# A change to a kernel

A Trainium2 kernel in raw Bass. Each change is traced through the code before it is run; then its result is given, and at the end why.

## The inputs

From the reference program:

~~~python
kernel_name = 'mk_prb_d2_jaxref_r8_c255a3'
~~~

The reference program's inputs, by name, type and shape:

~~~text
L0_attn_hidden_states: float32 [2, 1024, 256]
L0_attn_Wq: float32 [256, 256]
L0_attn_Wk: float32 [256, 256]
L0_attn_Wv: float32 [256, 256]
L0_attn_Wo: float32 [256, 256]
L0_attn_bank_weights: float32 [16, 4]
L0_attn_memories: float32 [4, 16, 16, 16]
L0_attn_memory_norms: float32 [4, 16, 16]
L0_ffn_w_gating: float32 [2, 256, 1024]
L0_ffn_w_linear: float32 [1024, 256]
L1_attn_wq: float32 [256, 3072]
L1_attn_wkv_a: float32 [256, 128]
L1_attn_wkv_b: float32 [64, 4096]
L1_attn_wo: float32 [2048, 256]
L1_attn_kv_norm_w: float32 [64]
L1_ffn_W_router: float32 [256, 8]
L1_ffn_W_gate: float32 [256, 688]
L1_ffn_W_up: float32 [256, 688]
L1_ffn_W_down: float32 [688, 256]
L1_ffn_sA_gate: float32 [256, 8]
L1_ffn_sB_gate: float32 [8, 688]
L1_ffn_sA_up: float32 [256, 8]
L1_ffn_sB_up: float32 [8, 688]
L1_ffn_sA_down: float32 [688, 8]
L1_ffn_sB_down: float32 [8, 256]
L1_ffn_A_gate: float32 [8, 256, 8]
L1_ffn_B_gate: float32 [8, 8, 688]
L1_ffn_A_up: float32 [8, 256, 8]
L1_ffn_B_up: float32 [8, 8, 688]
L1_ffn_A_down: float32 [8, 688, 8]
L1_ffn_B_down: float32 [8, 8, 256]
L1_ffn_expert_bias: float32 [8]
~~~

## The kernel

This version passes the check below. Parts that the changes do not touch are left out, as marked.

~~~python
import concourse.bass as bass
from concourse import mybir
from contextlib import ExitStack
B, T, D = 2, 1024, 256
H0, D0, NB = 16, 16, 4
HID = 1024
H, NOPE, ROPE, VD, KVR = 16, 128, 64, 128, 64
E, RANK, DFF = 8, 8, 688
CH = 512
NC = T // CH
TPC = CH // 128
KD = D // 128
FM = [(m * 128, min(128, DFF - m * 128)) for m in range((DFF + 127) // 128)]
NM = len(FM)
FULL, REST = FM[-1]
UP = FULL + 64
GUP = UP + DFF
SCALE = (NOPE + ROPE) ** -0.5
LN_EPS, MEM_EPS, RMS_EPS = 1e-5, 1e-6, 1e-6
# ... lines 20 to 26 left out
C_BLK = C_TRI + 64
C_COS = C_BLK + 64
C_SIN = C_COS + 8 * 64
C_END = C_SIN + 8 * 64
def fused_two_layers(nc, x_in, const_in, wq0_in, wo0_in, mem_in, mnorm_in, mrow_in, bw_in, bwself_in,
# ... lines 32 to 36 left out
    with ctx:
        def sb(name, shape, dt=fp32):
            return ctx.enter_context(nc.sbuf_tensor(name, shape, dt))
        def sem(name):
            return ctx.enter_context(nc.semaphore(name))
        xg = sb("xg", [128, NC, TPC, D])
        const = sb("const", [128, C_END])
        ident = const[:, C_ID:C_ID + 128]
        sel = const[:, C_SEL:C_TRI].rearrange("p (j c) -> p j c", j=8)
        tri = const[:, C_TRI:C_BLK].rearrange("p (e f) -> p e f", e=E)
        blk = const[:, C_BLK:C_COS]
        cos = const[:, C_COS:C_SIN].rearrange("p (t r) -> p t r", t=8)
        sin = const[:, C_SIN:C_END].rearrange("p (t r) -> p t r", t=8)
# ... lines 50 to 56 stand in the diff
        mrow = sb("mrow", [64, D0])
        bw = sb("bw", [64, NB])
        bwself = sb("bwself", [64, 1])
        bankw = sb("bankw", [128, 1])
        bsm = sb("bsm", [64, 16])
        wg8 = sb("wg8", [128, KD, 2, HID], fp8)
# ... lines 63 to 71 left out
        GUH = sb("GUH", [128, KD, GUP], bf16)
# ... lines 73 to 87 left out
        XH = sb("XH", [128, KD, CH], bf16)
        XL = sb("XL", [128, KD, CH], bf16)
# ... lines 90 to 99 left out
        ARENA = 27904
        arena = sb("arena", [128, ARENA])
# ... lines 102 to 109 left out
        cut = Cut()
# ... lines 111 to 119 left out
        cut = Cut()
        QTH = cut.take(H * CH // 2, bf16).rearrange("p (h n) -> p h n", h=H)
        QTL = cut.take(H * CH // 2, bf16).rearrange("p (h n) -> p h n", h=H)
# ... lines 123 to 129 left out
        ctok = cut.take(TPC * 128).rearrange("p (t c) -> p t c", t=TPC)
        cut = Cut()
# ... lines 132 to 137 stand in the diff
        rlow = cut.take(CH // 4, bf16)
        r_wg = arena[:, cut.at:cut.at + 2 * KD * HID].rearrange("p (k g d) -> p k g d", k=KD, g=2)
        gcp = cut.take(4 * CH, bf16).rearrange("p (b g n) -> p b g n", b=4, g=2)
        ucp = cut.take(4 * CH, bf16).rearrange("p (b g n) -> p b g n", b=4, g=2)
# ... lines 142 to 147 left out
        xq8 = cut.take(KD * CH // 4, fp8).rearrange("p (k n) -> p k n", k=KD)
        l0_low = cut.at
        xn = cut.take(TPC * D).rearrange("p (t d) -> p t d", t=TPC)
        xnT = cut.take(KD * CH).rearrange("p (k n) -> p k n", k=KD)
        r_wqT = cut.take(H * D).rearrange("p (h d) -> p h d", h=H)
        cut = Cut()
# ... lines 154 to 181 left out
        ps = ctx.enter_context(nc.psum_tensor("ps", [128, 8, 512], fp32))
# ... lines 183 to 185 left out
            return ps[:, bank:bank + 2, :].rearrange("p b (t d) -> p (b t) d", t=2)
        loads = ["ident", "const", "small", "wq0", "l0", "wg", "wl", "lora", "gu", "wd", "tail", "kva", "wq", "late"]
# ... lines 188 to 193 stand in the diff
        prep_lo = sem("prep_lo")
        prep_small = sem("prep_small")
        prep_link = sem("prep_link")
        wq_hi = sem("wq_hi")
        wq_lo = sem("wq_lo")
        wqr_hi = sem("wqr_hi")
        g_hi = sem("g_hi")
        g_lo = sem("g_lo")
        prep_dve = sem("prep_dve")
        prep_act = sem("prep_act")
# ... lines 204 to 210 stand in the diff
        z_ready zw_ready z2T_ready z2h_ready z2l_ready y2_ready y2_added
        qp_ready qn_ready qc_ready qr_ready qrope_parts qt_ready qth_ready qtl_ready
        rough_ready max_ready nm_ready maxd_ready maxm_ready st_ready ph_ready pl_ready pv_done
        cv_ready linv_ready ctok_ready ct_ready cth_ready ctl_ready
        o_ready out_added""".split()
        S = {n: sem(n) for n in names}
        stored = sem("stored")
# ... lines 218 to 234 left out
        def score_bank(c, u):
            return 2 + u % RING if c else (2, 4, 5)[u]
        def weight_buffer(c, par, u):
            return u % RING if c else 3 * par + u
        def turned_bank(c, pair):
            final = isinstance(pair, int) and pair == H // 2 - 1
            return (3 if final else 7) if c else (2 if final else 3)
        GU, WD, WQ, G = 0, 4, 4 + NM // 2, 8 + NM // 2
        def prep_bank(i):
            if i < WD:
                return ps[:, 0:2, :].rearrange("p b n -> p (b n)")
# ... lines 246 to 252 left out
        def projection_columns(g):
            return [(slice(0, DFF), slice(0, DFF))] if g == 0 else \
# ... lines 255 to 260 stand in the diff
            return i // TPC, i % TPC
# ... lines 262 to 266 left out
        def _(sp):
            def load(dst, src, name):
                sp.dma_start(dst, src).then_inc(ld[name], 16)
            def x_rows(b, c):
                return x_in[b, row(c), :].rearrange("(t p) d -> p t d", p=128)
            def out_rows(b, c):
# ... lines 273 to 279 stand in the diff
            load(r_lora[0:72, :], lora_in, "lora")
            load(r_gu.rearrange("p k g n -> p k (g n)"), wgu_in.rearrange("(k p) g n -> p k (g n)", p=128), "gu")
            load(r_wd[:, 0:NM - 1, :], wd_in[0:(NM - 1) * 128, :].rearrange("(m p) n -> p m n", p=128), "wd")
# ... lines 283 to 298 left out
            for b in range(B):
                for c in range(NC):
                    sp.wait_ge(S["out_added"], (b * NC + c + 1) * TPC)
# ... lines 302 to 307 left out
        def _(pool):
# ... lines 309 to 319 left out
            def split_small():
# ... lines 321 to 326 left out
                pool.wait_ge(ld["tail"], 80)
# ... lines 328 to 330 left out
                for high, low, full in pairs:
                    nc.gpsimd.tensor_tensor(low, full, high, ALU.subtract).then_inc(prep_small, 1)
            def prep_low(i):
                pool.wait_ge(prep_hi, i + 1)
                if i < WD:
                    k, g = i // 2, i % 2
                    for dst, src_cols in projection_columns(g):
                        last = nc.gpsimd.tensor_tensor(GUL[:, k, dst], r_gu[:, k, g, src_cols], GUH[:, k, dst],
                                                       ALU.subtract)
                    last.then_inc(prep_lo, 1)
                else:
# ... lines 342 to 348 stand in the diff
            for n in range(B * NC):
# ... lines 350 to 353 left out
                NJ = TPC * (c + 1)
                def jn(h, j):
                    return b * (3 * TPC * H) + c * (TPC * H) + h * NJ + j
                def diagonal_max(h, par):
# ... lines 358 to 360 left out
                    else:
                        pool.wait_ge(S["max_ready"], jn(h, NJ - 1) + 1)
# ... lines 363 to 421 left out
        def _(act):
            def load(dst, src, name):
                act.dma_start(dst, src).then_inc(ld[name], 16)
# ... lines 425 to 433 left out
            def prep_high(i):
                if i < WQ:
                    act.wait_ge(prep_sum, i + 1)
                if i < WD:
                    k, g = i // 2, i % 2
                    for dst, src_cols in projection_columns(g):
                        ins = nc.scalar.copy(GUH[:, k, dst], r_gu[:, k, g, src_cols])
                    ins.then_inc(prep_hi, 1)
# ... lines 442 to 454 left out
                else:
                    j = i - G
                    act.wait_ge(prep_mm, i + 1)
                    nc.scalar.copy(GH[:, 2 * j:2 * j + 2, :], prep_bank(i).rearrange("p (h d) -> p h d", h=2)) \
                        .then_inc(g_hi, 1)
# ... lines 460 to 481 stand in the diff
                    nc.scalar.activation(inner[:, q % 2], gcp[:, q], ACT.Square).then_inc(S["sq_ready"], 1)
                def tanh(q):
                    i = n * 4 + q
                    act.wait_ge(S["inner_ready"], i + 1)
                    if q >= 2:
                        act.wait_ge(S["act8_ready"], i - 1)
                    nc.scalar.activation(tanhg[:, q % 2], inner[:, q % 2], ACT.Tanh).then_inc(S["tanh_ready"], 1)
                def prep(*units):
                    if n == 0:
                        for i in units:
                            prep_high(i)
                copies(0)
                copies(1)
                prep(GU)
                tanh(0)
                prep(GU + 1)
                tanh(1)
                prep(GU + 2)
                copies(2)
                prep(GU + 3)
                act.wait_ge(S["comb_done"], 8 * n + 8)
                nc.scalar.copy(combT, ps[:, 6:8, :]).then_inc(S["combT_ready"], 1)
                copies(3)
                prep(WD, WD + 1)
                tanh(2)
                tanh(3)
                prep(WD + 2, WQ, WQ + 1)
                for g in range(2):
                    act.wait_ge(S["y0_ready"], 2 * n + g + 1)
                    nc.scalar.copy(fb[:, 2 * g:2 * g + 2], ps[:, 4 + g, :].rearrange("p (t d) -> p t d", t=2)) \
                        .then_inc(S["fb_ready"], 1)
# ... lines 513 to 519 stand in the diff
                act.wait_ge(S["kvc_ready"], n + 1)
                nc.scalar.copy(kvs, ps[:, 6, :].rearrange("p (t c) -> p t c", t=TPC)).then_inc(S["kvs_ready"], 1)
                act.wait_ge(S["xawT_ready"], n + 1)
                nc.scalar.copy(ZH, ps[:, 7, :]).then_inc(S["zh_ready"], 1)
# ... lines 524 to 530 left out
                def hidden_high(m):
                    w = rows_of(m)
                    act.wait_ge(S["hf_ready"], n * NM + m + 1)
                    nc.scalar.copy(HH[0:w, m], hf[0:w, m % 2]).then_inc(S["hh_ready"], 1)
# ... lines 535 to 537 left out
                nc.scalar.copy(KTH[:, row(c)], ps[:, 7, :]).then_inc(S["kth_ready"], 1)
# ... lines 539 to 567 left out
                NJ = TPC * (c + 1)
                def jn(h, j):
                    return b * (3 * TPC * H) + c * (TPC * H) + h * NJ + j
                NU = len(UNITS[c])
                def exps(h, par, u):
# ... lines 573 to 579 left out
                    nc.scalar.activation(s, s, ACT.Exp).then_inc(S["ph_ready"], 1)
                def copy_context(h, par):
# ... lines 582 to 584 left out
                    nc.scalar.copy(cv[:, :, 0:65], context_bank(par)[:, :, 0:65]).then_inc(S["cv_ready"], 1)
                def context_high(pair):
                    act.wait_ge(S["ct_ready"], n * (H // 2) + pair + 1)
                    nc.scalar.copy(QTH[:, pair, :] if isinstance(pair, int) else
                                   QTH[:, bass.ds(pair, 1), :].rearrange("p a n -> p (a n)"),
                                   ps[:, turned_bank(c, pair), :]).then_inc(S["cth_ready"], 1)
                def step(h, par, pair=None, first=False):
                    for u in range(NU):
                        if c and u == 3 and not first:
                            copy_context(h - 1, 1 - par)
                        if pair is not None and u == (7 if c else 1):
                            context_high(pair)
# ... lines 597 to 604 left out
                with act.Fori(1 if c else 2, H // 2 - 1) as hp:
                    step(hp * 2, 0, pair=hp - 1 if c else hp - 2)
                    step(hp * 2 + 1, 1)
                step(H - 2, 0, pair=H // 2 - 2 if c else H // 2 - 3)
# ... lines 609 to 623 stand in the diff
            count = [0]
            def own(ins):
                count[0] += 1
                ins.then_inc(prep_dve, 1)
                dve.wait_ge(prep_dve, count[0])
            k_link = [0]
            def linked(ins):
                k_link[0] += 1
                ins.then_inc(link, 1)
                dve.wait_ge(link, k_link[0])
            def row_stats(n):
                c = n % NC
                halves = [range(2 * g, 2 * g + 2) for g in range(2)]
                for g, ts in enumerate(halves):
                    for t in ts:
                        ins = v.bn_stats(stats[:, t, :], xg[:, c, t, :])
                    if g:
                        linked(ins)
                for ts in halves:
                    for t in ts:
                        ins = v.bn_aggr(mv[:, t, :], stats[:, t, :])
# ... lines 645 to 647 left out
                    v.tensor_scalar(ve[:, s], mv[:, s, 1], LN_EPS, None, ALU.add).then_inc(S["var_ready"], 1)
            def normalise_rows(n, l):
                i, c = 2 * n + l, n % NC
                for g in range(2):
                    dve.wait_ge(S["rstd_ready"], 2 * i + g + 1)
                    for t in (2 * g, 2 * g + 1):
                        ins = v.tensor_scalar(xn[:, t, :], xg[:, c, t, :], mv[:, t, 0:1], rstd[:, t:t + 1],
                                              ALU.subtract, ALU.mult)
                    ins.then_inc(S["xn_ready"], 1)
            def prep_add(i):
                dve.wait_ge(prep_mm, i + 1)
                if i < WD:
# ... lines 660 to 662 left out
                    ins = v.scalar_tensor_tensor(r_gu[:, k, g, :], prep_bank(i)[:, 0:DFF], 1.0 / RANK, r_gu[:, k, g, :],
                                                 ALU.mult, ALU.add)
                else:
                    if i == WD:
                        dve.wait_ge(ld["wd"], 32)
                    for a, (m, w) in enumerate(wd_blocks(i - WD)):
                        ins = v.scalar_tensor_tensor(r_wd[0:w, m, :], prep_bank(i)[0:w, a * D:a * D + D],
# ... lines 670 to 682 left out
            def output_weights_low(j):
                dve.wait_ge(g_hi, j + 1)
                v.tensor_tensor(GL[:, 2 * j:2 * j + 2, :], prep_bank(G + j).rearrange("p (h d) -> p h d", h=2),
                                GH[:, 2 * j:2 * j + 2, :], ALU.subtract).then_inc(g_lo, 1)
# ... lines 687 to 689 left out
            dve.wait_ge(ld["small"], 48)
# ... lines 691 to 694 left out
            def add_output(n, t):
                dve.wait_ge(S["o_ready"], n * TPC + t + 1)
# ... lines 697 to 703 stand in the diff
                c = n % NC
                def prep(*units):
                    if prev is None:
                        for i in units:
                            prep_add(i)
                if prev is None:
                    normalise_rows(n, 0)
                    v.tensor_copy(identb[:, :], ident)
                    v.tensor_copy(maskb[:, :], const[:, C_MASK:C_MASK + 128])
                    dve.wait_ge(prep_act, 2)
# ... lines 714 to 738 stand in the diff
                    linked(v.tensor_tensor(t, t, gcp[:, q], ALU.mult))
                    linked(v.tensor_scalar(t, t, GELU_C, None, ALU.mult))
                    linked(v.tensor_tensor(t, t, gcp[:, q], ALU.add))
                    v.tensor_scalar(t, t, GELU_S, None, ALU.mult).then_inc(S["inner_ready"], 1)
                def gelu_outer(*qs):
                    def step_of(ins):
                        k_link[0] += 1
                        ins.then_inc(link, 1)
# ... lines 747 to 759 left out
                def weigh(j):
                    i = n * 8 + j
                    dve.wait_ge(S["rbc_ready"], i + 1)
                    if j >= 4:
                        dve.wait_ge(S["comb_done"], i - 3)
# ... lines 765 to 783 stand in the diff
                    weigh(j)
                prep(GU + 3)
# ... lines 786 to 801 left out
                for g in range(2):
                    add_feed_forward(g)
                    ts = range(2 * g, 2 * g + 2)
                    for t in ts:
                        ins = v.bn_stats(stats[:, t, :], xg[:, c, t, :])
                    linked(ins)
                    for t in ts:
                        ins = v.bn_aggr(mv[:, t, :], stats[:, t, :])
                    linked(ins)
                    s = slice(2 * g, 2 * g + 2)
                    v.tensor_scalar(ve[:, s], mv[:, s, 1], LN_EPS, None, ALU.add).then_inc(S["var_ready"], 1)
# ... lines 813 to 816 left out
                if prev is None:
                    query_weights_low(2)
                    query_weights_low(3)
                    dve.wait_ge(ld["kva"], 48)
            def last_block_weights():
                dve.wait_ge(pads_set, 9)
                dve.wait_ge(ld["tail"], 80)
                for g in range(2):
                    r, at = slice(64 * g, 64 * g + 64), slice(64 * g, 64 * g + REST)
                    linked(v.tensor_copy(BRH[r, at], r_bgu[r, FULL:DFF]))
                    v.tensor_tensor(BRL[r, at], r_bgu[r, FULL:DFF], BRH[r, at], ALU.subtract).then_inc(prep_small, 1)
                v.tensor_copy(ADH[64:64 + REST, NM - 1, :], r_ad[0:REST, NM - 1, :]).then_inc(prep_small, 1)
                v.tensor_copy(BDH[64:128, :], r_bd[0:64, :]).then_inc(prep_small, 1)
            def layer1(n):
                b, c = n // NC, n % NC
# ... lines 832 to 838 stand in the diff
                        .then_inc(S["xsplit_ready"], 1)
                dve.wait_ge(S["th_ready"], n + 1)
                linked(v.tensor_scalar(th, th, 1.0, 0.5, ALU.add, ALU.mult))
# ... lines 842 to 856 left out
                for g in range(2):
                    a = token_major_all(4)[:, :, E + 64 * g:E + 64 * g + 64]
                    ins = v.tensor_tensor(xaw[:, :, 64 * g:64 * g + 64].rearrange("p t (e r) -> p t e r", e=E),
# ... lines 860 to 938 left out
                NJ = TPC * (c + 1)
                def jn(h, j):
                    return b * (3 * TPC * H) + c * (TPC * H) + h * NJ + j
                def units(j):
                    return (0, 1) if j == 0 else (j + 1,) if j + 1 < NJ else ()
                def row_max(h, par, j):
                    t, half = rough_tile(c, j)
                    w = (t + 1) * 128 if half == c else 512
                    at = t * (c + 1) + half
                    dve.wait_ge(S["rough_ready"], jn(h, j) + 1)
                    bank = j % 2 + (4 if isinstance(h, int) and h == 0 else 0)
                    v.tensor_reduce(pm[:, par, at:at + 1], ps[:, bank, 0:w], AX.X, ALU.max, negate=True) \
                        .then_inc(S["max_ready"], 1)
                def join_max(h, par):
                    two = pm[:, par, :].rearrange("p (t a) -> p t a", a=2)
                    dve.wait_ge(S["max_ready"], jn(h, NJ - 1) + 1)
# ... lines 955 to 961 left out
                def invert(h):
                    dve.wait_ge(S["cv_ready"], n * H + h + 1)
                    v.reciprocal(linv[:, :], cv[:, :, 64]).then_inc(S["linv_ready"], 1)
                def context_low(pair):
                    dve.wait_ge(S["cth_ready"], n * (H // 2) + pair + 1)
                    at = (lambda q: q[:, pair, :]) if isinstance(pair, int) else \
                        (lambda q: q[:, bass.ds(pair, 1), :].rearrange("p a n -> p (a n)"))
                    v.tensor_tensor(at(QTL), ps[:, turned_bank(c, pair), :], at(QTH), ALU.subtract).then_inc(S["ctl_ready"], 1)
                def step(h, par, pair=None, first=False, last=False):
                    for u in range(NU):
                        if not last:
                            for j in units(u):
# ... lines 974 to 988 left out
                def next_stats(i):
                    xr = xg[:, (n + 1) % NC]
                    if i == 0:
                        dve.wait_ge(x_loaded[(n + 1) % NC], ((n + 1) // NC) * 16 + 16)
                    if i < TPC:
                        ins = v.bn_stats(stats[:, i, :], xr[:, i, :])
                        if i == TPC - 1:
                            linked(ins)
                    elif i == TPC:
                        for t in range(TPC):
                            ins = v.bn_aggr(mv[:, t, :], stats[:, t, :])
# ... lines 1000 to 1003 left out
                            v.tensor_scalar(ve[:, s], mv[:, s, 1], LN_EPS, None, ALU.add).then_inc(S["var_ready"], 1)
# ... lines 1005 to 1023 left out
                step(H - 2, 0, pair=None if c else H // 2 - 3)
                step(H - 1, 1, pair=H // 2 - 2 if c else None, last=True)
                p_low(H - 1, 1, NU - 1)
# ... lines 1027 to 1039 stand in the diff
        def _(pe):
            mm = nc.tensor.matmul
            def prep_product(i):
                if i < WD:
                    k, g = i // 2, i % 2
                    if i == GU:
                        pe.wait_ge(ld["lora"], 16)
                        pe.wait_ge(prep_dve, 6)
# ... lines 1048 to 1059 left out
                elif i < G:
                    k, hh = (i - WQ) // 2, (i - WQ) % 2
                    if i < WQ + 2:
                        pe.wait_ge(prep_sum, i - 1)
                        pe.wait_ge(ld["wq"], 32)
# ... lines 1065 to 1070 left out
                else:
                    j = i - G
                    if j == 0:
                        pe.wait_ge(ld["late"], 48)
# ... lines 1075 to 1082 left out
            def split3(ps_out, pairs, start=True, stop=True):
                for i, ((lh, ll), (rh, rl_)) in enumerate(pairs):
                    mm(ps_out, lh, rh, start=start and i == 0, stop=False)
# ... lines 1086 to 1106 stand in the diff
                                                  for h in range(half * H // 4, (half + 1) * H // 4)],
                              start=half == 0, stop=half == 1)
                if half:
                    last.then_inc(S["o_ready"], 1)
            def stay_awake(bank, count):
# ... lines 1112 to 1118 stand in the diff
                            output_half(prev, i)
                def prep(*units):
                    if prev is None:
                        for i in units:
                            prep_product(i)
                def normaliser():
# ... lines 1125 to 1148 stand in the diff
                        pe.wait_ge(S["sn_ready"], n * 8 + 8)
                    for g in range(2):
# ... lines 1151 to 1172 stand in the diff
                        pe.wait_ge(S["sn_ready"], n * 8 + j - 3)
                    for r in range(2):
# ... lines 1175 to 1184 left out
                pe.wait_ge(S["up_copied"], n * 4 + 2)
# ... lines 1186 to 1226 left out
            def layer1(n):
                b, c = n // NC, n % NC
                transposes(2 * n + 1)
                if n == 0:
                    pe.wait_ge(ld["kva"], 48)
                    pe.wait_ge(wq_lo, 4)
                    pe.wait_ge(prep_lo, WQ)
# ... lines 1234 to 1240 stand in the diff
                last.then_inc(S["ra_ready"], 1)
                for t in range(TPC):
                    if t % 2 == 0:
                        pe.wait_ge(S["xsplit_ready"], 2 * n + 1 + t // 2)
# ... lines 1245 to 1248 left out
                def gate_up(m, sides=(0, 1)):
# ... lines 1250 to 1257 left out
                    for g in sides:
                        at = m0 + g * (UP + REST)
# ... lines 1260 to 1360 left out
                def jn(h, j):
                    return b * (3 * TPC * H) + c * (TPC * H) + h * NJ + j
# ... lines 1363 to 1401 left out
                def less_max(h, par, u):
# ... lines 1403 to 1406 left out
                    for k, (j, t0, at) in enumerate(UNITS[c][u]):
                        end = k == len(UNITS[c][u]) - 1
                        if joined(c, j):
                            last = mm(ps[:, score_bank(c, u), at:at + 128], maxm[:, par, t0, :], identb[:, :],
                                      start=False, stop=end and t0 == TPC - 1)
                            t0, at = t0 + 1, at + 128
# ... lines 1413 to 1416 left out
                def values(h, par, u, turned=None):
                    if u == 0 and not (isinstance(h, int) and h < 2):
                        pe.wait_ge(S["cv_ready"], n * H + h - 1)
                    if c and u == 0 and turned is not None:
                        pe.wait_ge(S["ctl_ready"], n * (H // 2) + turned)
# ... lines 1422 to 1431 left out
                def turn_context(pair):
                    pe.wait_ge(S["ctok_ready"], n * H + pair * 2 + 2)
                    if not isinstance(pair, int) or pair:
                        pe.wait_ge(S["ctl_ready"], n * (H // 2) + pair)
                    for t in range(TPC):
                        last = nc.tensor.transpose(ps[:, turned_bank(c, pair), t * 128:t * 128 + 128], ctok[:, t, :],
                                                   ident)
                    last.then_inc(S["ct_ready"], 1)
                def step(h, par, pair=None, turned=None, first=False, last=False):
                    for u in range(NU):
# ... lines 1442 to 1474 left out
                step(H - 2, 0, pair=H // 2 - 2 if c else H // 2 - 3)
                step(H - 1, 1, turned=H // 2 - 1, last=True)
                if not c:
# ... lines 1478 to 1500 stand in the diff
    k = np.zeros((128, C_END), np.float32)
# ... lines 1502 to 1523 left out
def kernel(**inputs):
# ... lines 1525 to 1530 left out
    mnorm = np.zeros((128, KD, NB, H0), np.float32)
# ... lines 1532 to 1537 left out
    bank = i["L0_attn_bank_weights"]
# ... lines 1539 to 1576 left out
    ins, args = {}, []
    for name, a in arrays.items():
        a = np.ascontiguousarray(a)
        ins[name + "_dram"] = a
        args.append(nc.dram_tensor(name + "_dram", a.shape, mybir.dt.from_np(a.dtype), kind="ExternalInput").ap())
    args.append(nc.dram_tensor("out_dram", (B, T, D), mybir.dt.float32, kind="ExternalOutput").ap())
# ... lines 1583 to 1585 left out
~~~

## The check

Each version is built for the chip and then run in the instruction-level simulator with its race detector on. The run must end, and the outputs must be finite and agree with the reference within bounds. A version can fail by a data race, a semaphore race, a deadlock, NaN or inf, wrong values, a read of memory that it has not written, or a refusal by the build. The simulator fills memory that was never written with NaN and refuses most reads of bytes that still belong to an earlier tile. The race detector takes semaphore waits and drains, with what follows from them, as order. Queue order serves between TensorE's matmuls and transposes, except in the row-tile case below; on another engine it does not order a compute instruction's write after an earlier compute instruction's read, whatever the distance. It also counts as data races, when nothing orders them, two engines on one PSUM bank and 32-partition quadrant, reads included; two matmuls from different row tiles of one tiling mode into one bank and quadrant; and two Pool instructions in which different Q7 cores both read or both write the same 16 partitions, the cores being counted from each operand's start partition. A wait on an engine's compute instruction covers its earlier compute instructions. Most reads of SBUF or PSUM bytes last written under another tensor's name are refused, padding included.

## Change 1, to the kernel above

~~~diff
--- before.py
+++ after.py
@@ -50,7 +50,8 @@
         identb = sb("identb", [128, 128], bf16)
         maskb = sb("maskb", [128, 128], bf16)
         selb = sb("selb", [128, 2, 8, 128], bf16)
-        wq0 = sb("wq0", [128, KD, D])
+        wq0H = sb("wq0H", [128, KD, D], bf16)
+        wq0L = sb("wq0L", [128, KD, D], bf16)
         wo0 = sb("wo0", [128, KD, D])
         mem = sb("mem", [128, 8, 128])
         mnorm = sb("mnorm", [128, KD, 64])
@@ -132,6 +133,7 @@
         cut.at = H * CH
         ex = cut.take(KD * CH).rearrange("p (k n) -> p k n", k=KD)
         sig = cut.take(KD * CH).rearrange("p (k n) -> p k n", k=KD)
+        r_wq0 = arena[:, cut.at:cut.at + KD * D].rearrange("p (k d) -> p k d", k=KD)
         sn = cut.take(4 * CH).rearrange("p (b n) -> p b n", b=4)
         rnorm = cut.take(CH // 2)
         rhigh = cut.take(CH // 4, bf16)
@@ -188,6 +190,8 @@
         ld = {n: sem("loaded_" + n) for n in loads}
         x_loaded = [sem(f"x_loaded{c}") for c in range(NC)]
         sums_ready = sem("sums_ready")
+        wq0_split = sem("wq0_split")
+        gates_quantised = sem("gates_quantised")
         prep_mm = sem("prep_mm")
         prep_sum = sem("prep_sum")
         prep_hi = sem("prep_hi")
@@ -204,7 +208,7 @@
         half_set = sem("half_set")
         pads_set = sem("pads_set")
         link = sem("dve_link")
-        names = """var_ready rstd_ready xn_ready xT_ready xnT_ready xq8_ready xsplit_ready q_ready e_ready sig_ready
+        names = """var_ready rstd_ready xn_ready xT_ready xnT_ready xhigh_ready xlow_ready xq8_ready xsplit_ready q_ready norm_read e_ready sig_ready
         gu_ready gate_copied up_copied sq_ready inner_ready tanh_ready act8_ready norm_ready r_ready rbc_ready sn_ready comb_done
         combT_ready y0_ready y1_ready fb_ready ra_ready th_ready kvc_ready kvs_ready kss_ready knr_ready ktok_ready
         kT_ready kth_ready ktl_ready xaw_ready xawT_ready zh_ready zl_ready m_ready tt_ready hf_ready hh_ready hs_ready
@@ -255,6 +259,10 @@
                 [(slice(UP + REST, GUP), slice(0, FULL)), (slice(UP, UP + REST), slice(FULL, DFF))]
         def output_bank(n, t):
             return (0, 1, 4, 5)[t] if n == B * NC - 1 else t % 2
+        def turned_rows(i, g):
+            return ps[:, (6 if i % 2 else 0) + g, :].rearrange("p (k n) -> p k n", k=KD)
+        def up_bank(q):
+            return 4 if q else 6
         def token_half(g):
             return slice(g * CH // 2, (g + 1) * CH // 2)
         def query_step(i):
@@ -273,7 +281,7 @@
                 return out[b, row(c), :].rearrange("(t p) d -> p t d", p=128)
             load(const[:, 0:C_SEL], const_in[:, 0:C_SEL], "ident")
             sp.dma_start(xg[:, 0], x_rows(0, 0)).then_inc(x_loaded[0], 16)
-            load(wq0[:, :, :], wq0_in.rearrange("(k p) n -> p k n", p=128), "wq0")
+            load(r_wq0, wq0_in.rearrange("(k p) n -> p k n", p=128), "wq0")
             load(mem[:, :, :], mem_in, "l0")
             load(r_wg.rearrange("p k g n -> p k (g n)"), wg_in.rearrange("(k p) g n -> p k (g n)", p=128), "wg")
             load(r_wl, wl_in.rearrange("(k p) n -> p k n", p=128), "wl")
@@ -342,7 +350,11 @@
                     for m, w in wd_blocks(i - WD):
                         last = nc.gpsimd.tensor_tensor(WDL[0:w, m, :], r_wd[0:w, m, :], WDH[0:w, m, :], ALU.subtract)
                     last.then_inc(prep_lo, 1)
+            pool.wait_ge(ld["wq0"], 16)
+            nc.gpsimd.tensor_copy(wq0H[:, :, :], r_wq0).then_inc(wq0_split, 1)
             row_scales(0, 0)
+            pool.wait_ge(wq0_split, 1)
+            nc.gpsimd.tensor_tensor(wq0L[:, :, :], r_wq0, wq0H[:, :, :], ALU.subtract).then_inc(wq0_split, 1)
             split_small()
             for i in range(WQ):
                 prep_low(i)
@@ -460,22 +472,27 @@
             def rope_high(k):
                 act.wait_ge(ld["late"], 48)
                 nc.scalar.activation(WQH[:, k, :, 64:128], r_wqr[:, k], ACT.Copy, scale=SCALE).then_inc(wqr_hi, 1)
-            def copy_turned(i):
+            def rows_high(n):
                 for g in range(2):
-                    act.wait_ge(S["xT_ready"], 2 * i + g + 1)
-                    nc.scalar.copy(xnT[:, :, token_half(g)], ps[:, 6 + g, :].rearrange("p (k n) -> p k n", k=KD)) \
-                        .then_inc(S["xnT_ready"], 1)
-            def layer0(n):
+                    act.wait_ge(S["xT_ready"], 4 * n + g + 1)
+                    nc.scalar.copy(XH[:, :, token_half(g)], turned_rows(2 * n, g)).then_inc(S["xhigh_ready"], 1)
+            def copy_turned(n):
+                for g in range(2):
+                    act.wait_ge(S["xT_ready"], 4 * n + 3 + g)
+                    nc.scalar.copy(xnT[:, :, token_half(g)], turned_rows(2 * n + 1, g)).then_inc(S["xnT_ready"], 1)
+            def layer0(n, last_context=None):
                 if n == 0:
-                    copy_turned(0)
+                    rows_high(0)
                 for g in range(KD):
                     act.wait_ge(S["q_ready"], KD * n + g + 1)
-                    nc.scalar.activation(ex[:, g], ps[:, 6 + g, :], ACT.Exp).then_inc(S["e_ready"], 1)
+                    nc.scalar.activation(ex[:, g], ps[:, 4 + g, :], ACT.Exp).then_inc(S["e_ready"], 1)
+                if last_context:
+                    last_context()
                 def copies(q):
                     i = n * 4 + q
                     act.wait_ge(S["gu_ready"], i + 1)
                     nc.scalar.copy(gcp[:, q], ps[:, 2:4, :]).then_inc(S["gate_copied"], 1)
-                    nc.scalar.copy(ucp[:, q], ps[:, 4:6, :]).then_inc(S["up_copied"], 1)
+                    nc.scalar.copy(ucp[:, q], ps[:, up_bank(q):up_bank(q) + 2, :]).then_inc(S["up_copied"], 1)
                     act.wait_ge(S["gate_copied"], i + 1)
                     if q >= 2:
                         act.wait_ge(S["tanh_ready"], i - 1)
@@ -513,7 +530,7 @@
                 prep(WQ + 2, WQ + 3)
             def layer1(n):
                 b, c = n // NC, n % NC
-                copy_turned(2 * n + 1)
+                copy_turned(n)
                 act.wait_ge(S["ra_ready"], n + 1)
                 nc.scalar.activation(th, token_major_all(4)[:, :, 0:E], ACT.Tanh, scale=0.5) \
                     .then_inc(S["th_ready"], 1)
@@ -609,15 +626,17 @@
                 step(H - 1, 1)
                 if not c:
                     context_high(H // 2 - 2)
+                if n + 1 < B * NC:
+                    rows_high(n + 1)
                 copy_context(H - 1, 1)
-                if n + 1 < B * NC:
-                    copy_turned(2 * n + 2)
-                context_high(H // 2 - 1)
+                return lambda: context_high(H // 2 - 1)
             layer0(0)
             for n in range(B * NC):
-                layer1(n)
+                last_context = layer1(n)
                 if n + 1 < B * NC:
-                    layer0(n + 1)
+                    layer0(n + 1, last_context)
+                else:
+                    last_context()
         @block.vector
         def _(dve):
             v = nc.vector
@@ -697,7 +716,16 @@
                 v.tensor_tensor(xg[:, n % NC, t], xg[:, n % NC, t], ps[:, output_bank(n, t), 0:D],
                                 ALU.add) \
                     .then_inc(S["out_added"], 1)
-            def layer0(n, prev):
+            def rows_low(n):
+                for g in range(2):
+                    dve.wait_ge(S["xhigh_ready"], 2 * n + g + 1)
+                    v.tensor_tensor(XL[:, :, token_half(g)], turned_rows(2 * n, g), XH[:, :, token_half(g)],
+                                    ALU.subtract).then_inc(S["xlow_ready"], 1)
+            def rows_quantised(n):
+                for g in range(2):
+                    ins = v.tensor_copy(xq8[:, :, token_half(g)], turned_rows(2 * n, g), saturate=True)
+                ins.then_inc(S["xq8_ready"], 1)
+            def layer0(n, prev, last_context=None):
                 def output(t):
                     if prev is not None:
                         add_output(prev, t)
@@ -714,25 +742,24 @@
                     own(v.tensor_reduce(bsm[:, 2:3], bsm[:, 4:8], AX.X, ALU.add))
                     own(v.reciprocal(bsm[:, 3:4], bsm[:, 2:3]))
                     own(v.tensor_tensor(bsm[:, 9:10], bsm[:, 8:9], bsm[:, 3:4], ALU.mult))
+                    rows_low(n)
+                rows_quantised(n)
+                for g in range(KD):
+                    dve.wait_ge(S["e_ready"], KD * n + g + 1)
+                    linked(v.tensor_scalar(ex[:, g], ex[:, g], 1.0, None, ALU.min))
+                    ins = v.scalar_tensor_tensor(sig[:, g], ps[:, 4 + g, :], 1.0, ex[:, g], ALU.add, ALU.max)
+                ins.then_inc(S["sig_ready"], 1)
+                if prev is not None:
+                    last_context()
+                if prev is None:
+                    dve.wait_ge(ld["wg"], 16)
+                    v.tensor_copy(wg8[:, :, :, :], r_wg, saturate=True).then_inc(gates_quantised, 1)
                     dve.wait_ge(sums_ready, 1)
                     own(v.tensor_scalar(bankw[0:64, :], ps[0:64, 0, 0:1], MEM_EPS, bsm[:, 9:10], ALU.is_ge, ALU.mult))
                     v.tensor_copy(bankw[64:128, :], bankw[0:64, :])
                     dve.wait_ge(ld["const"], 16)
                     for r in range(2):
                         v.tensor_copy(selb[64 * r:64 * r + 64, r, :, :], sel[64 * r:64 * r + 64])
-                else:
-                    dve.wait_ge(S["xnT_ready"], 4 * n + 2)
-                    v.tensor_copy(xq8, xnT, saturate=True).then_inc(S["xq8_ready"], 1)
-                for g in range(KD):
-                    dve.wait_ge(S["e_ready"], KD * n + g + 1)
-                    linked(v.tensor_scalar(ex[:, g], ex[:, g], 1.0, None, ALU.min))
-                    ins = v.scalar_tensor_tensor(sig[:, g], ps[:, 6 + g, :], 1.0, ex[:, g], ALU.add, ALU.max)
-                ins.then_inc(S["sig_ready"], 1)
-                if prev is None:
-                    dve.wait_ge(ld["wg"], 16)
-                    v.tensor_copy(wg8[:, :, :, :], r_wg, saturate=True)
-                    dve.wait_ge(S["xnT_ready"], 2)
-                    v.tensor_copy(xq8, xnT, saturate=True).then_inc(S["xq8_ready"], 1)
                 def gelu_inner(q):
                     dve.wait_ge(S["sq_ready"], n * 4 + q + 1)
                     t = inner[:, q % 2]
@@ -765,19 +792,21 @@
                     v.tensor_tensor(sn[:, j % 4], sig[:, j // 4], ps[:, 2 + j % 4, :], ALU.mult) \
                         .then_inc(S["sn_ready"], 1)
                 dve.wait_ge(S["norm_ready"], n + 1)
-                linked(v.tensor_scalar(rnorm, ps[:, 6, 0:CH // 2], MEM_EPS, None, ALU.max))
+                v.tensor_scalar(rnorm, ps[:, 4, 0:CH // 2], MEM_EPS, None, ALU.max).then_inc(S["norm_read"], 1)
+                dve.wait_ge(S["norm_read"], n + 1)
                 linked(v.reciprocal(rnorm, rnorm))
                 linked(v.tensor_scalar(rhigh, rnorm, bankw[:, :], None, ALU.mult))
                 v.scalar_tensor_tensor(rlow, rnorm, bankw[:, :], rhigh, ALU.mult, ALU.subtract) \
                     .then_inc(S["r_ready"], 1)
+                prep(GU)
+                gelu_inner(0)
+                prep(GU + 1)
+                for j in range(4):
+                    weigh(j)
+                prep(GU + 2)
                 if prev is None:
                     dve.wait_ge(ld["wl"], 16)
                     v.tensor_copy(wl8[:, :, :], r_wl, saturate=True)
-                gelu_inner(0)
-                prep(GU, GU + 1)
-                for j in range(4):
-                    weigh(j)
-                prep(GU + 2)
                 output(0)
                 gelu_inner(1)
                 for j in range(4, 8):
@@ -832,7 +861,7 @@
                 if n == 0:
                     last_block_weights()
                 for g in range(2):
-                    dve.wait_ge(S["xnT_ready"], 4 * n + 3 + g)
+                    dve.wait_ge(S["xnT_ready"], 2 * n + 1 + g)
                     ts = token_half(g)
                     linked(v.tensor_copy(XH[:, :, ts], xnT[:, :, ts]))
                     v.tensor_tensor(XL[:, :, ts], xnT[:, :, ts], XH[:, :, ts], ALU.subtract) \
@@ -1027,13 +1056,17 @@
                 if not c:
                     invert(H - 2)
                     context_low(H // 2 - 2)
+                if n + 1 < B * NC:
+                    rows_low(n + 1)
                 invert(H - 1)
-                context_low(H // 2 - 1)
+                return lambda: context_low(H // 2 - 1)
             layer0(0, None)
             for n in range(B * NC):
-                layer1(n)
+                last_context = layer1(n)
                 if n + 1 < B * NC:
-                    layer0(n + 1, n)
+                    layer0(n + 1, n, last_context)
+                else:
+                    last_context()
             for t in range(TPC):
                 add_output(B * NC - 1, t)
         @block.tensor
@@ -1086,21 +1119,19 @@
                     mm(ps_out, lh, rl_, start=False, stop=False)
                     last = mm(ps_out, ll, rh, start=False, stop=stop and i == len(pairs) - 1)
                 return last
-            def transposes(i, halves=(0, 1)):
-                for g in halves:
+            def transposes(i):
+                for g in range(2):
                     pe.wait_ge(S["xn_ready"], 2 * i + g + 1)
                     for k in range(KD):
                         for t in (2 * g, 2 * g + 1):
-                            last = nc.tensor.transpose(ps[:, 6 + g, (2 * k + t % 2) * 128:(2 * k + t % 2 + 1) * 128],
+                            last = nc.tensor.transpose(turned_rows(i, g)[:, k, (t % 2) * 128:(t % 2) * 128 + 128],
                                                        xn[:, t, k * 128:k * 128 + 128], ident)
                     last.then_inc(S["xT_ready"], 1)
             def output_half(n, i):
                 t, half = i // 2, i % 2
                 tok = slice(t * 128, t * 128 + 128)
-                if n == B * NC - 1 and i == 0:
-                    pe.wait_ge(S["ctl_ready"], n * H // 2 + H // 4)
-                elif i == 0 or n == B * NC - 1 and i == 1:
-                    pe.wait_ge(S["ctl_ready"], (n + 1) * H // 2)
+                if i < 2:
+                    pe.wait_ge(S["ctl_ready"], n * H // 2 + (i + 1) * H // 4)
                 if half == 0 and t >= 2 and n < B * NC - 1:
                     pe.wait_ge(S["out_added"], n * TPC + t - 1)
                 last = split3(ps[:, output_bank(n, t), 0:D], [((QTH[:, h, tok], QTL[:, h, tok]), (GH[:, h, :], GL[:, h, :]))
@@ -1112,7 +1143,7 @@
                 for _ in range(count):
                     mm(ps[:, bank, :], onesb[:, :], onesb[:, :].unsqueeze(1).broadcast_to([128, TPC, 128]),
                        start=True, stop=True)
-            def layer0(n, prev):
+            def layer0(n, prev, last_context=None):
                 def output(*halves):
                     if prev is not None:
                         for i in halves:
@@ -1125,24 +1156,32 @@
                     pe.wait_ge(S["sig_ready"], n + 1)
                     for r in range(2):
                         for k in range(KD):
-                            last = mm(ps[64 * r:64 * r + 64, 6, 0:CH // 2], mnorm[:, k, :],
+                            last = mm(ps[64 * r:64 * r + 64, 4, 0:CH // 2], mnorm[:, k, :],
                                       sig[:, k, r * CH // 2:(r + 1) * CH // 2], start=k == 0, stop=k == KD - 1)
                     last.then_inc(S["norm_ready"], 1)
                 if prev is None:
                     pe.wait_ge(ld["ident"], 16)
                     transposes(2 * n)
-                    pe.wait_ge(ld["const"], 16)
-                    pe.wait_ge(prep_dve, 2)
-                    mm(ps[0:64, 0, 0:1], blk[0:64, :], bsm[:, 1:2], start=True, stop=True).then_inc(sums_ready, 1)
-                    pe.wait_ge(ld["wq0"], 16)
-                pe.wait_ge(S["xnT_ready"], 4 * n + 2)
+                    pe.wait_ge(wq0_split, 2)
+                pe.wait_ge(S["xhigh_ready"], 2 * n + 2)
                 for g in range(KD):
                     for k in range(KD):
-                        last = mm(ps[:, 6 + g, :], wq0[:, k, g * 128:g * 128 + 128], xnT[:, k, :],
-                                  start=k == 0, stop=k == KD - 1)
+                        for w in (wq0H, wq0L):
+                            mm(ps[:, 4 + g, :], w[:, k, g * 128:g * 128 + 128], XH[:, k, :],
+                               start=k == 0 and w is wq0H, stop=False)
+                pe.wait_ge(S["xlow_ready"], 2 * n + 2)
+                for g in range(KD):
+                    for k in range(KD):
+                        last = mm(ps[:, 4 + g, :], wq0H[:, k, g * 128:g * 128 + 128], XL[:, k, :],
+                                  start=False, stop=k == KD - 1)
                     last.then_inc(S["q_ready"], 1)
+                if prev is not None:
+                    last_context()
+                    pe.wait_ge(S["cv_ready"], n * H)
                 def ffn0(q):
                     i = n * 4 + q
+                    if q == 1:
+                        pe.wait_ge(S["norm_read"], n + 1)
                     if q >= 1:
                         pe.wait_ge(S["up_copied"], i)
                     if q == 2:
@@ -1151,22 +1190,30 @@
                         for a in range(2):
                             h = 2 * q + a
                             for k in range(KD):
-                                last = mm(ps[:, 2 + 2 * g + a, :], wg8[:, k, g, h * 128:h * 128 + 128],
+                                last = mm(ps[:, (up_bank(q) if g else 2) + a, :], wg8[:, k, g, h * 128:h * 128 + 128],
                                           xq8[:, k, :], start=k == 0, stop=k == KD - 1)
                     last.then_inc(S["gu_ready"], 1)
                 if prev is None:
+                    pe.wait_ge(ld["const"], 16)
+                    pe.wait_ge(prep_dve, 2)
+                    pe.wait_ge(S["xq8_ready"], n + 1)
+                    mm(ps[0:64, 0, 0:1], blk[0:64, :], bsm[:, 1:2], start=True, stop=True).then_inc(sums_ready, 1)
+                pe.wait_ge(S["xq8_ready"], n + 1)
+                if prev is None:
                     pe.wait_ge(ld["l0"], 48)
-                    stay_awake(2, 8)
                     normaliser()
-                    stay_awake(2, 5)
-                pe.wait_ge(S["xq8_ready"], n + 1)
+                    pe.wait_ge(gates_quantised, 1)
                 ffn0(0)
                 if prev is not None:
                     normaliser()
                 output(0)
                 prep(GU)
+                if prev is None:
+                    stay_awake(5, 6)
                 ffn0(1)
                 prep(GU + 1)
+                if prev is None:
+                    stay_awake(7, 8)
                 output(1)
                 def spread(j):
                     if j >= 4:
@@ -1234,7 +1281,7 @@
                     pe.wait_ge(prep_small, 9)
                 for t in range(TPC):
                     if t % 2 == 0:
-                        pe.wait_ge(S["xnT_ready"], 4 * n + 3 + t // 2)
+                        pe.wait_ge(S["xnT_ready"], 2 * n + 1 + t // 2)
                     for k in range(KD):
                         last = mm(token_major(4, t)[:, 0:136], xnT[:, k, t * 128:t * 128 + 128], ra[:, k, :],
                                   start=k == 0, stop=k == KD - 1)
@@ -1478,23 +1525,20 @@
                     turn_context(H // 2 - 2)
                 for u in range(NU - LAG, NU):
                     if u == NU - 1 and n + 1 < B * NC:
-                        pe.wait_ge(S["cv_ready"], (n + 1) * H - 1)
-                        transposes(2 * n + 2, halves=(0,))
+                        pe.wait_ge(S["max_ready"], jn(H - 1, NJ - 1) + 1)
+                        transposes(2 * n + 2)
                     values(H - 1, 1, u)
-                if n + 1 < B * NC:
-                    pe.wait_ge(S["cv_ready"], (n + 1) * H)
-                    transposes(2 * n + 2, halves=(1,))
-                else:
+                if n + 1 == B * NC:
                     output_half(n, 0)
-                turn_context(H // 2 - 1)
-                if n + 1 == B * NC:
+                    turn_context(H // 2 - 1)
                     for t in range(1, TPC):
                         output_half(n, 2 * t)
+                return lambda: turn_context(H // 2 - 1)
             layer0(0, None)
             for n in range(B * NC):
-                layer1(n)
+                last_context = layer1(n)
                 if n + 1 < B * NC:
-                    layer0(n + 1, n)
+                    layer0(n + 1, n, last_context)
             for t in range(TPC):
                 output_half(B * NC - 1, 2 * t + 1)
 def _constants(np):
~~~

### Trace

1. The hunks, in order.
 - SBUF: `wq0` fp32 becomes `wq0H`/`wq0L` bf16, the same total bytes.
 - Arena: `r_wq0` overlays the start of `sn`.
 - Semaphores: `wq0_split`, `gates_quantised`, `xhigh_ready`, `xlow_ready`, `norm_read`.
 - Helpers: `turned_rows(i, g)` gives bank 0+g for even i and 6+g for odd i. `up_bank(q)` gives 6 for q=0, else 4.
 - SP loads `r_wq0`. Pool makes the two halves.
 - ACT: `rows_high` writes XH, `copy_turned(n)` serves layer 1 only, exps read banks 4 and 5, and the last `context_high` is deferred into the next `layer0`.
 - DVE: `rows_low`, `rows_quantised`, deferred `context_low`, norm read from bank 4, `wl8` moved later, `prep(GU)` earlier.
 - PE: transposes to banks 0/1, q as three bf16 products into 4/5, deferred `turn_context`, normaliser in bank 4, `stay_awake` on 5 and 7, ffn0(0) up in 6/7.

2. `r_wq0`. The cut starts at 8192; `ex` and `sig` take 1024 words each, so `r_wq0` is 10240..10751 and `sn[:, 0]` is the same range. Could `weigh(0)` overwrite it before Pool reads it? DVE waits `rbc_ready`, which PE raises after `pe.wait_ge(wq0_split, 2)`. Pool's subtract is the second increment, and Pool waits for its own copy first. All operands are SBUF starting at partition 0, which Pool may access. Closed.

3. Start, n=0. PE transposes g=0 into bank 0 and g=1 into bank 1, raising `xT_ready` to 1 and 2. ACT reads bank g after g+1, and DVE `rows_low` reads bank g after `xhigh_ready` g+1. ACT on bank 1 beside DVE on bank 0 uses different banks. DVE then reads both for `xq8`. The sums matmul into bank 0 follows `pe.wait_ge(S["xq8_ready"], n + 1)`. Closed.

4. Deadlock at n=0? DVE order is xq8, e_ready 1 and 2, sig, wg8, sums_ready. PE order is q (needs xhigh 2, xlow 2), sums (needs xq8 1), normaliser (needs sig 1), then `gates_quantised`. Each awaited instruction precedes the waiter's own dependency, so there is no cycle. The bankw write remains the last `own` of that group.

5. Counts. `transposes(2n)` brings `xT_ready` to 4n+2 and `transposes(2n+1)` to 4n+4. `rows_high` waits 4n+1+g and `copy_turned` waits 4n+3+g. `xnT_ready` now rises twice per n, and its printed users wait 2n+1+g. For n=3 the last value is 8 and the wait is 8. These agree.

6. Transposes of the next rows, in layer1(n). Banks 0/1 last held rough scores, read by `row_max`. PE waits `max_ready` at jn(15, NJ-1)+1: for b=0, c=0 that is 64, and for c=1 it is 64+120+7+1=192. Both are the final `row_max`. Closed. DVE's `rows_low(n + 1)` stands before `invert(H - 1)`, but its inputs come from PE transposes issued before the last `values`, whose DVE part `p_low(H - 1, 1, NU - 1)` is already issued. No cycle.

7. Normaliser and ffn0(1). Bank 4 is written after `sig_ready`, thus after the exp and sig reads. ffn0(1) overwrites bank 4 only after `norm_read` n+1, and banks 2/3 after `up_copied` 4n+1. `stay_awake(5, 6)` follows sig's read of bank 5, and `stay_awake(7, 8)` follows `up_copied` 1. Closed.

8. ffn0(0) up in banks 6/7. These held the contexts of heads 14 and 15. `pe.wait_ge(S["cv_ready"], n * H)` with the new n=1 waits for 16, all copied. Closed for 6/7.

9. ffn0(0) gate in banks 2/3. The question is who last used them. `turned_bank(c, pair)` for the final pair, integer 7, is 2 for c=0 and 3 for c=1. The deferred `turn_context(7)` now runs on PE inside `layer0(n, prev)`, directly after the q products:
 - `last_context()` writes bank 2 (prev=0, c=0) and raises `ct_ready`.
 - `pe.wait_ge(S["cv_ready"], n * H)` follows.
 - `pe.wait_ge(S["xq8_ready"], n + 1)` follows.
 - `ffn0(0)` then writes `ps[:, (up_bank(q) if g else 2) + a, :]`, so g=0, a=0 is bank 2 with start=True.

 Readers of the turned context are ACT's `nc.scalar.copy(QTH[:, pair, :] ..., ps[:, turned_bank(c, pair), :])` after `ct_ready`, then DVE's `context_low` after `cth_ready`, raising `ctl_ready`.

10. Does any PE wait cover those reads? `cv_ready` 16 comes from `copy_context(H - 1, 1)`, which ACT issues in layer1, before the exps and before `last_context()`. `xq8_ready` 2 comes from `rows_quantised(n)`, which DVE issues before its `last_context()`. Inside ffn0, q=0 meets none of the `norm_read`, `up_copied` or `sn_ready` waits. `gates_quantised` and the sums wait are only for `prev is None`. The normaliser, with its `sig_ready` wait, comes after ffn0(0) when `prev` exists; even `sig_ready` is raised before DVE's `last_context()`. The first `ctl_ready` wait is in `output_half(prev, 0)`, after ffn0(0), and for i=0 it asks only n*8+4. In turn_context, `ctl_ready` is waited at n*8+7, the earlier pairs only.

11. Before the change, PE also waited for `xq8_ready`, but DVE issued the xq8 copy after `context_low(H // 2 - 1)`, so that wait covered both readers. The reorder removed that cover. At prev=0 the collision is bank 2. At prev=1 it is bank 3, reached by the a=1 gate product. At prev=2 it is bank 2 again. After the final block the deferred calls run with no following ffn0.

12. By then `cv_ready` and `xq8_ready` are normally met, because `turn_context` itself needed `ctok_ready`, which lies behind the last context copy. PE therefore runs from the four transposes almost directly into the gate product, while ACT has only just received `ct_ready`. The Trainium skill's PSUM page says two engines on one bank and quadrant collide without arbitration and must be guarded by semaphore. The write-after-read is unordered as well, so QTH and QTL would take gate data.

13. Remaining places. The `wl8` copy now follows `gelu_inner(0)`, so `tanh(0)` is no longer held behind it; whether `r_wl` shares words with `tanhg` depends on omitted lines. Where `ctok` lies relative to `ex` and `xq8` is also omitted. Neither is needed for the verdict. `output_half` i<2 waits n*8+4 and n*8+8, matching the head halves it reads.

14. Weighing. The bank 2/3 conflict between ffn0(0) of layer0(1) and the last context reads of layer1(0) has no ordering edge on any schedule, and is met before any output is compared. Wrong values would be its consequence, not the first report. The forecast is a data race.

Verdict before the run: it fails with a data race (chance of passing: 3 in 100).

### Result

The version failed with a data race.

~~~text
PsumBankConflict: PSUM bank conflict (core 0): Activation READ(ps) and the earlier PE WRITE(ps) both use PSUM bank 2, partitions 0-31, and nothing orders them: the earlier instruction is PE instruction #1648 and engine Activation is only synchronized with PE instructions through #1646.
Prior Instruction I-6674 :  PE Matmult out=[dt.float32@ps_set+1024:[[4096, 128], [1, 512]]] in=[dt.float8e4@arena_set+86528:[[111616, 128], [1, 512]], dt.float8e4@wg8_set+2048:[[4096, 128], [1, 128]]] start_tensor_calc=False stop_tensor_calc=True tile_size=(128, 128) tile_position=(0, 0) 
Current Instruction I-1232 : ACT TensorCopy wait:S[ct_ready]>=8 out=[dt.bfloat16@arena_set+3584:[[55808, 128], [1, 512]]] in=[dt.float32@ps_set+1024:[[4096, 128], [1, 512]]]  update:S[cth_ready]++1
  Fi
~~~

## Trying a fix

Steps 9 to 11 found this fault. PE #1648 writes bank 2, `g=0`, `a=0`; its `wg8_set+2048` marks `k=1`. The activation waiting `ct_ready>=8` is `context_high(7)`, reading bank 2. Its PE cover ends at #1646. The message is cut after "Fi". The repair needs an edge from both readers before `ffn0(0)`.

~~~diff
--- before.py
+++ after.py
@@ -1179,4 +1179,5 @@
                     last_context()
                     pe.wait_ge(S["cv_ready"], n * H)
+                    pe.wait_ge(S["ctl_ready"], n * H // 2)
                 def ffn0(q):
                     i = n * 4 + q
~~~

`ctl_ready` rises eight times per block, so n * 8 names the final `context_low`, which itself waits for the final `context_high`. Both bank reads then precede `ffn0(0)`, for bank 2 and bank 3 alike. Neither reader needs that product: the exps need only `q_ready`, already raised, so no cycle appears. The main risk is a fault hidden behind this one, such as `ctok` sharing arena words with `ex`, `sig` or `xq8`, whose placement is left out. Chance of passing: 76 in 100.

The patched version passed the check.

The run confirms that order from the last `context_low` to `ffn0(0)` suffices in the simulator; the patched version was not run on a chip. The patch cures the fault. It gives up the overlap of `ffn0(0)` with the exps, `sig` and the last context reads. The `cv_ready` wait before it is now redundant. `normaliser()`, which writes bank 4, could be issued ahead of the new wait. The `ctok` risk was named as resting on left-out lines.

## Why change 1 failed

In the passing kernel DVE issued the xq8 copy after `context_low(H // 2 - 1)`, so PE's `xq8_ready` wait covered both readers of the turned bank. The deciding rule is in the message and the Trainium skill's PSUM page: accesses of one bank and quadrant by two engines need a semaphore. That page measures error 1004 and wrong reads, so a chip is exposed too (not run).

The trace in hindsight. The forecast was right, by the real cause. Steps 9 to 11 decided it, and they hold. The numbers 10240 to 10751, 64, 192 and n*8+7 recount correctly.

Step 12 is false in "`cv_ready` and `xq8_ready` are normally met, because `turn_context` itself needed `ctok_ready`". The chain behind the context copy gives `cv_ready` only; `xq8_ready` comes from `rows_quantised`, which DVE issues after `invert(H - 1)`. The race does not depend on it.

Step 8's "contexts of heads 14 and 15" in banks 6 and 7 rests on the left-out `context_bank`; the removed waits on `cv_ready`, `(n + 1) * H - 1` before bank 6 and `(n + 1) * H` before bank 7, agree with it. The patched version passing settles, for the simulator, the `wl8` and `ctok` doubts of step 13.

To carry over. When a read or write is moved later on its engine past an instruction whose semaphore another engine awaits, recheck that engine's later accesses that conflict with it: in SBUF those to the same bytes where either side writes, in PSUM any to the same bank and quadrant. The old wait may have covered the moved access only through queue position.
